# A change to a kernel

A Trainium2 kernel in Tile for eight cores. Each change is traced through the code before it is run; then its result is given, and at the end why.

## The inputs

From the reference program:

~~~python
kernel_name = 'mk_metaformer_d2_conv_nhwc256_r4_7118b2'
~~~

The reference program's inputs, by name, type and shape, before any split over the cores:

~~~text
x: bfloat16 [8, 56, 56, 64]
L0_conv_qkv_w: bfloat16 [192, 64]
L0_conv_qkv_b: bfloat16 [192]
L0_conv_lepe_w: bfloat16 [64, 1, 3, 3]
L0_conv_lepe_b: bfloat16 [64]
L0_conv_out_w: bfloat16 [64, 64]
L0_conv_out_b: bfloat16 [64]
L0_ffn_router_w: bfloat16 [8, 64]
L0_ffn_w1: bfloat16 [8, 64, 64]
L0_ffn_b1: bfloat16 [8, 64]
L0_ffn_w2: bfloat16 [8, 64, 64]
L0_ffn_b2: bfloat16 [8, 64]
L1_conv_kernel: bfloat16 [3, 3, 64, 64]
L1_ffn_gate_w: bfloat16 [64, 8]
L1_ffn_gate_b: bfloat16 [8]
L1_ffn_W1: bfloat16 [8, 64, 128]
L1_ffn_b1: bfloat16 [8, 128]
L1_ffn_W2: bfloat16 [8, 128, 64]
L1_ffn_b2: bfloat16 [8, 64]
~~~

## The kernel

This version passes the check below. Lines that stand in the diff are not repeated here, as marked.

~~~python
import numpy as np
from contextlib import ExitStack
from concourse import mybir
import concourse.bass as bass
F32 = mybir.dt.float32
BF = mybir.dt.bfloat16
F16 = mybir.dt.float16
U32 = mybir.dt.uint32
ALU = mybir.AluOpType
AF = mybir.ActivationFunctionType
AX = mybir.AxisListType
P, T, C = 112, 28, 64
NR = 49
HP = 58
GT = 448
def input_shard_spec():
# ... lines 17 to 37 stand in the diff
        tc.add_manual_dep(a.ins, b.ins.name, NOSYNC, reason="order")
    with ExitStack() as st:
        cp = st.enter_context(tc.sbuf_pool(name="cp", bufs=1))
        def load(shape, dt, src, name, eng=SP):
            t = cp.tile(shape, dt, name=name)
            eng.dma_start(out=t[:], in_=src)
            return t
        x = cp.tile([P, T, C], BF, name="x_bf")
        xsrc = ins["x"][:, :, :, :].flatten().rearrange("(t p c) -> p t c", p=P, t=T)
# ... lines 47 to 66 stand in the diff
        gw = cp.tile([65, 8], BF, name="gw")
        SP.dma_start(out=gw[0:64], in_=ins["L1_ffn_gate_w"][:, :])
        SP.dma_start(out=gw[64:65], in_=ins["L1_ffn_gate_b"][:].rearrange("(o e) -> o e", o=1))
        w1b = cp.tile([65, 8, 128], BF, name="w1b")
        SP.dma_start(out=w1b[0:64], in_=ins["L1_ffn_W1"][:, :, :].rearrange("e i o -> i e o"))
        SP.dma_start(out=w1b[64:65], in_=ins["L1_ffn_b1"][:, :].rearrange("(a e) o -> a e o", a=1))
        w2b = load([128, 8, 64], BF, ins["L1_ffn_W2"][:, :, :].rearrange("e h d -> h e d"), "w2b")
        b2b = load([8, 64], BF, ins["L1_ffn_b2"][:, :], "b2b")
        def h16(src, shape, name, eng=G):
# ... lines 76 to 150 stand in the diff
                sq = lnp.tile([P, 7, C], F32, name="sq", bufs=2)
                vr = lnp.tile([P, 7], F32, name="vr", bufs=2)
                V.tensor_reduce(sm[:], x[:, sl, :], AX.X, ALU.add)
                V.tensor_scalar(sm[:], sm[:], 1.0 / C, None, ALU.mult)
                V.tensor_tensor(out=xc[:], in0=x[:, sl, :], in1=sm[:].unsqueeze(2).broadcast_to([P, 7, C]), op=ALU.subtract)
                S.activation(sq[:], xc[:], AF.Square)
# ... lines 157 to 204 stand in the diff
            V.tensor_copy(bb[:], pB[:])
            V.tensor_scalar(nb3[:], bb[:], -3.0000015, None, ALU.mult)
# ... lines 207 to 240 stand in the diff
                SP.dma_start(out=kg[:, i, :], in_=kT[:, bass.ds(rv * 64, 64)])
                SP.dma_start(out=vg[(i % 2) * 64:(i % 2) * 64 + 64, i // 2, :, :], in_=va[:, bass.ds(rv, 1), :, :])
            kgs[r], vgs[r] = kg, vg
        def scores(u):
# ... lines 245 to 251 stand in the diff
            d["nm2"] = aw.tile([128, 2], F32, name="nm2", bufs=5)
            d["et"] = aw.tile([128, 2], F32, name="et", bufs=4)
            d["e"] = aw.tile([128, 2, 256], F32, name="e", bufs=6)
            U[u] = d
        def mx(u, it):
            for j in range(2):
                V.max(U[u]["mk"][:, j, it * 8:it * 8 + 8], U[u]["sp"][:, j, :])
        def sgn(u, it):
            d = U[u]
            sg = aw.tile([128, 2, 256], BF, name="sg", bufs=6)
            for j in range(2):
                S.activation(sg[:, j, :], d["sp"][:, j, :], AF.Sign, bias=d["mk"][:, j, it * 8 + 7:it * 8 + 8], scale=-1.0)
            d["sg"] = sg
        def acc(u):
            d = U[u]
            sg = d["sg"]
            for j in range(2):
                PE.matmul(d["sp"][:, j, :], bdiag[:, 2 * (u % 2) + j, :], sg[:, j, :], start=False, stop=True, skip_group_check=True)
        def first(u):
            d = U[u]
            mx(u, 0)
            V.tensor_scalar(d["nm"][:], d["mk"][:, :, 0], -1.0, None, ALU.mult)
            G.tensor_tensor(out=d["nm2"][:], in0=d["nm"][:], in1=nb3[:, 2 * (u % 2):2 * (u % 2) + 2], op=ALU.add)
            for j in range(2):
                S.activation(d["e"][:, j, :], d["sp"][:, j, :], AF.Exp, bias=d["nm"][:, j:j + 1])
            sgn(u, 0)
        def last(u):
            d = U[u]
            mx(u, 3)
            V.tensor_tensor(out=d["et"][:], in0=d["mk"][:, :, 31], in1=d["nm2"][:], op=ALU.add)
        def eexp(u):
            S.activation(U[u]["et"][:], U[u]["et"][:], AF.Exp)
        def mask(u, j):
            d = U[u]
            if j == 0:
                d["mm"] = aw.tile([128, 2, 256], F16, name="mm")
                d["pp"] = aw.tile([128, 2, 256], F16, name="pp", bufs=5)
            G.tensor_scalar(d["mm"][:, j, :], d["e"][:, j, :], d["et"][:, j:j + 1], None, ALU.is_ge)
            G.tensor_tensor(out=d["pp"][:, j, :], in0=d["mm"][:, j, :], in1=d["e"][:, j, :], op=ALU.mult)
        R = {}
        def ptr(r):
            pT = pss.tile([128, 2, 4, 128], F16, name="pT")
            for p in range(4):
                for hf in range(2):
                    PE.transpose(pT[:, hf, p, :], U[2 * r + p // 2]["pp"][:, p % 2, hf * 128:hf * 128 + 128], ident[:])
            U.pop(2 * r)
            U.pop(2 * r + 1)
            R[r] = [pT]
        def pcopy(r):
            pTs = aw.tile([128, 2, 4, 128], F16, name="pTs")
            V.tensor_copy(pTs[:], R[r][0][:])
            R[r].append(pTs)
        def pvm(r):
            g, k = divmod(r, 7)
            if k == 0:
                pog[g] = pw.tile([128, 7, 4, 17], F32, name="po")
            pv = pss.tile([128, 4, 17], F32, name="pT")
            for p in range(4):
                for hf in range(2):
                    PE.matmul(pv[:, p, :], R[r][1][:, hf, p, :], vgs[r][:, hf, p, :], start=(hf == 0), stop=(hf == 1))
            R[r].append(pv)
        def pvc(r):
            g, k = divmod(r, 7)
            V.tensor_copy(pog[g][:, k], R[r][2][:])
            R.pop(r)
        def norm(g):
            po = pog[g]
            rec = pw.tile([128, 7, 4, 1], F32, name="rec", bufs=1)
            V.reciprocal(rec[:], po[:, :, :, 16:17])
            o = pw.tile([128, 7, 4, 8], F16, name="o")
            for par in range(2):
                sl = slice(par * 64, par * 64 + 64)
                V.tensor_tensor(out=o[sl], in0=po[sl, :, :, par * 8:par * 8 + 8],
                                in1=rec[sl].broadcast_to([64, 7, 4, 8]), op=ALU.mult)
            oT = pss.tile([32, 7, 2, 64], F16, name="pst", bufs=2)
            for k in range(7):
                PE.transpose(oT[:, k].rearrange("c a q -> c (a q)"), o[:, k].rearrange("q p d -> q (p d)"), ident[:])
            yield 2
            aT = pw.tile([32, 7, 2, 64], F16, name="aT")
            S.copy(aT[:], oT[:])
            aTg[g] = aT
        def ln_tok(xT_, eps, src):
            pc = pss.tile([P, 4, C], F32, name="pst", bufs=2)
            for j in range(4):
                PE.matmul(pc[:, j, :], xT_[:, j * P:(j + 1) * P], cen[:])
            yield 2
            cc_ = pw.tile([P, 4, C], F32, name="cc_")
            V.tensor_copy(cc_[:], pc[:])
            sq = pw.tile([P, 4, C], F32, name="sq")
            S.activation(sq[:], cc_[:], AF.Square)
            yield 2
            vr = pw.tile([P, 4], F32, name="vr")
            V.tensor_reduce(vr[:], sq[:], AX.X, ALU.add)
            rs = rstd_(vr[:], eps, pw, 4)
            yield 3
            V.tensor_tensor(out=src[:], in0=cc_[:], in1=rs[:].unsqueeze(2).broadcast_to([P, 4, C]), op=ALU.mult)
        def transp4(src, dst, n=C):
            pt = pss.tile([n, 4, P], F16, name="pst", bufs=2)
            for j in range(4):
                PE.transpose(pt[:, j, :], src[:, j, :], ident[0:P, 0:P])
            yield 2
            S.copy(dst, pt[:].rearrange("c t p -> c (t p)"))
        def router(yT_, kk, rhs, renorm, res):
            pl = pss.tile([P, 4, 8], F32, name="pst", bufs=2)
            for j in range(4):
                PE.matmul(pl[:, j, :], yT_[0:kk, j * P:(j + 1) * P], rhs)
            sh = [P, 4, 8]
            def tl(name, shape=sh, dt=F32):
                return pw.tile(shape, dt, name=name)
            lg, e1, e2, l2, ex = tl("lg"), tl("e1"), tl("e2"), tl("l2"), tl("ex")
            m1, z, p1, p2, d2 = (tl(n, [P, 4]) for n in ("m1", "z", "p1", "p2", "d2"))
            cw = tl("cw", sh, F16)
            def bc(a):
                return a[:].unsqueeze(2).broadcast_to(sh)
            yield 3
            V.tensor_copy(lg[:], pl[:])
            V.tensor_reduce(m1[:], lg[:], AX.X, ALU.max)
            V.tensor_tensor(out=ex[:], in0=lg[:], in1=bc(m1), op=ALU.subtract)
            V.tensor_scalar(e1[:], ex[:], 0.0, None, ALU.is_ge)
            S.activation(ex[:], ex[:], AF.Exp)
            yield 2
            V.scalar_tensor_tensor(out=l2[:], in0=e1[:], scalar=-2.0, in1=ex[:], op0=ALU.mult, op1=ALU.add)
            V.tensor_reduce(z[:], ex[:], AX.X, ALU.add)
            V.tensor_reduce(d2[:], l2[:], AX.X, ALU.max)
            V.reciprocal(p1[:], z[:])
            V.tensor_tensor(out=e2[:], in0=l2[:], in1=bc(d2), op=ALU.is_equal)
            if renorm:
                V.scalar_tensor_tensor(out=z[:], in0=d2[:], scalar=1.0, in1=p1[:], op0=ALU.add, op1=ALU.mult)
                yield 1
                V.tensor_tensor(out=p2[:], in0=d2[:], in1=p1[:], op=ALU.mult)
                V.tensor_scalar(z[:], z[:], 1e-12, None, ALU.max)
                V.reciprocal(z[:], z[:])
                V.tensor_tensor(out=p1[:], in0=p1[:], in1=z[:], op=ALU.mult)
                V.tensor_tensor(out=p2[:], in0=p2[:], in1=z[:], op=ALU.mult)
            else:
                V.tensor_tensor(out=p2[:], in0=d2[:], in1=p1[:], op=ALU.mult)
            yield 1
            V.tensor_tensor(out=e1[:], in0=e1[:], in1=bc(p1), op=ALU.mult)
            V.tensor_tensor(out=e2[:], in0=e2[:], in1=bc(p2), op=ALU.mult)
            V.tensor_tensor(out=cw[:], in0=e1[:], in1=e2[:], op=ALU.add)
            cwT = pw.tile([8, GT], F16, name="cwT", bufs=4)
            yield from transp4(cw, cwT[:], 8)
            cd = dr.tile([8, GT], F16, name="cd", bufs=4)
            SP.dma_start(out=cd[:], in_=cwT[:])
            res.append((cwT, cd))
        def stA(g):
            while lock:
                yield 1
            lock.append(1)
            px = pss.tile([64, GT], F32, name="pacc")
            for k in range(9):
                PE.matmul(px[:], at[:, k, :], vTs[:, 8 * g + k // 3:8 * g + k // 3 + 8, k % 3:k % 3 + 56],
                          start=(k == 0), stop=False, skip_group_check=True)
                if k % 2 == 1:
                    yield 1
            for j in range(4):
                PE.matmul(px[:, j * P:(j + 1) * P], x[:, 4 * g + j, :], identb[0:P, 0:P], start=False, stop=False, skip_group_check=True)
            yield from norm(g)
            for par in range(2):
                PE.matmul(px[:], woTp[:, par, :], aTg[g][:, :, par, :].rearrange("c wr (hp wp) -> c hp wr wp", wp=8),
                          start=False, stop=(par == 1), skip_group_check=True)
            yield 2
            x1 = pw.tile([64, GT], F16, name="x1", bufs=3)
            S.activation(x1[:], px[:], AF.Identity, bias=bcol[:])
            lock.clear()
            y = pw.tile([P, 4, C], F16, name="yA")
            yield from ln_tok(x1, 1e-5, y)
            yT = yTa[g % 3]
            yield from transp4(y, yT[0:64, :])
            res = []
            yield from router(yT, 64, rwT[:], True, res)
            cwT, cd = res[0]
            cb = pw.tile([128, 4, GT], F16, name="cbA")
            for two in range(2):
# ... lines 426 to 463 stand in the diff
            yield from transp4(z, zTs[:, 1 + 8 * g:9 + 8 * g, 1:57])
        def stC(g):
            while lock:
                yield 1
            lock.append(1)
            px = pss.tile([64, GT], F32, name="pacc")
            for k in range(9):
                PE.matmul(px[:], kb[:, k, :], zTs[:, 8 * g + k // 3:8 * g + k // 3 + 8, k % 3:k % 3 + 56],
                          start=(k == 0), stop=False)
                if k % 2 == 1:
                    yield 1
            PE.matmul(px[:], ident[0:64, 0:64], x2g[g][:], start=False, stop=True)
            yield 2
            x3 = pw.tile([64, GT], F16, name="x3", bufs=3)
            S.copy(x3[:], px[:])
            lock.clear()
            y = pw.tile([P, 4, C], F16, name="yC")
            yield from ln_tok(x3, 1e-5, y)
            yT = yTb[g % 3]
            yield from transp4(y, yT[0:64, :])
            res = []
            yield from router(yT, 65, gw_h[:], False, res)
            cwT, cd = res[0]
# ... lines 487 to 502 stand in the diff
        LA = 4
        active, wins = [], []
        def pump():
            for ent in list(active):
                ent[1] -= 1
                while ent[1] <= 0:
                    n = next(ent[0], None)
                    if n is None:
                        active.remove(ent)
                        break
# ... lines 513 to 519 stand in the diff
                gather(r)
            scores(0)
            for s in range(NU + 9):
                g, k = divmod(s, 14)
                if s % 2 == 0 and s // 2 + LA < NR:
# ... lines 525 to 535 stand in the diff
                if ok(s - 4):
                    mask(s - 4, 0)
                if ok(s):
                    first(s)
                if ok(s - 3):
                    last(s - 3)
                    eexp(s - 3)
                if ok(s + 1):
                    scores(s + 1)
                pump()
                wpump(3)
                if ok(s):
                    acc(s)
                if not odd and 0 <= rr - 1 < NR:
                    pvc(rr - 1)
                if okr and odd:
                    pcopy(rr)
                pump()
                if ok(s - 4):
                    mask(s - 4, 1)
                if ok(s - 2):
                    mx(s - 2, 2)
                    sgn(s - 2, 2)
                    acc(s - 2)
                if okr and not odd:
                    ptr(rr)
                pump()
                wpump(5)
                if ok(s - 1):
                    mx(s - 1, 1)
                    sgn(s - 1, 1)
                    acc(s - 1)
                if okr and odd:
                    pvm(rr)
                pump()
# ... lines 571 to 587 stand in the diff
~~~

## The check

Each version is built for the chip and then run in the instruction-level simulator with its race detector on. The run must end, and the outputs must be finite and agree with the reference within bounds. A version can fail by a data race, a semaphore race, a deadlock, NaN or inf, wrong values, a read of memory that it has not written, or a refusal by the build. The simulator fills memory that was never written with NaN and refuses most reads of bytes that still belong to an earlier tile. Tile gives a tile its slot at its first write; tiles of one tag take their slots in the order in which the code first writes them, while other ready work may be reordered; a deadlock over slots is found when the kernel is built.

## Change 1, to the kernel above

~~~diff
--- before.py
+++ after.py
@@ -17,21 +17,25 @@
     return {"x": (("core_a", "core_b", "hbm"), None, None, None)}
 def _consts():
     ident = np.eye(128, dtype=np.float16)
-    hm = np.zeros((64, 4), np.float32)
+    hmr = np.zeros((65, 2, 2, 64), np.float16)
     ee = np.zeros((64, 4, 128), np.float32)
+    pool = np.zeros((P, 7), np.float16)
     for h in range(8):
-        hm[h * 8:(h + 1) * 8, h % 4] = 1.0
+        hmr[:, (h % 4) % 2, (h % 4) // 2, h * 8:(h + 1) * 8] = 0.125
         ee[h * 8:(h + 1) * 8, h // 2, (h % 2) * 64:(h % 2) * 64 + 64] = 1.0
+    for p in range(P):
+        pool[p, (p % 56) // 8] = 1.0
     cen = (np.eye(64) - np.ones((64, 64)) / 64).astype(np.float16)
-    return ident, hm, ee, cen
+    return ident, hmr, ee, cen, pool
 def kernel(tc, ins, outs):
     nc = tc.nc
     out = outs[0]
     V, S, G, PE, SP = nc.vector, nc.scalar, nc.gpsimd, nc.tensor, nc.sync
-    ident_n, hm_n, ee_n, cen_n = _consts()
+    ident_n, hm_n, ee_n, cen_n, pool_n = _consts()
     c_ident = nc.inline_tensor(ident_n, name="c_ident")
     c_hm = nc.inline_tensor(hm_n, name="c_hm")
     c_ee = nc.inline_tensor(ee_n, name="c_ee")
+    c_pool = nc.inline_tensor(pool_n, name="c_pool")
     c_cen = nc.inline_tensor(cen_n, name="c_cen")
     NOSYNC = mybir.DependencyInfo(mybir.DependencyClass.NoSync, mybir.DependencyReason.DATA)
     def after(a, b):
@@ -47,20 +51,22 @@
         for g in range(4):
             (SP, S)[g % 2].dma_start(out=x[:, g * 7:g * 7 + 7, :], in_=xsrc[:, g * 7:g * 7 + 7, :])
         ident = load([128, 128], F16, c_ident[:, :], "ident")
-        wqkv = load([64, 3, 64], BF, ins["L0_conv_qkv_w"][:, :].rearrange("(w o) c -> o w c", o=64), "wqkv")
+        wqkv = load([64, 3, 64], BF, ins["L0_conv_qkv_w"][:, :].rearrange("(w o) c -> o w c", o=64), "wqkv", S)
         wqT_b = cp.tile([65, 3, 64], BF, name="wqT_b")
-        SP.dma_start(out=wqT_b[64:65, :, :], in_=ins["L0_conv_qkv_b"][:].rearrange("(o w c) -> o w c", o=1, w=3))
-        hm = load([64, 4], F32, c_hm[:, :], "hm")
-        ee32 = load([64, 4, 128], F32, c_ee[:, :, :], "ee32")
+        S.dma_start(out=wqT_b[64:65, :, :], in_=ins["L0_conv_qkv_b"][:].rearrange("(o w c) -> o w c", o=1, w=3))
+        poolm = load([P, 7], F16, c_pool[:, :], "poolm")
+        hmr = load([65, 2, 2, 64], F16, c_hm[:, :, :, :], "hmr", S)
+        bq = load([64, 2], BF, ins["L0_conv_qkv_b"][0:128].rearrange("(w o) -> o w", o=64), "bq")
+        ee32 = load([64, 4, 128], F32, c_ee[:, :, :], "ee32", S)
+        wo = load([64, 64], BF, ins["L0_conv_out_w"][:, :], "wo")
+        lw = load([64, 9], BF, ins["L0_conv_lepe_w"][:, :, :, :].rearrange("c a h w -> c (a h w)"), "lw", S)
+        lb = load([64, 1], BF, ins["L0_conv_lepe_b"][:].rearrange("(c o) -> c o", o=1), "lb")
+        ob = load([64, 1], BF, ins["L0_conv_out_b"][:].rearrange("(c o) -> c o", o=1), "ob", S)
         cen = load([64, 64], F16, c_cen[:, :], "cen")
-        wo = load([64, 64], BF, ins["L0_conv_out_w"][:, :], "wo")
-        lw = load([64, 9], BF, ins["L0_conv_lepe_w"][:, :, :, :].rearrange("c a h w -> c (a h w)"), "lw")
-        lb = load([64, 1], BF, ins["L0_conv_lepe_b"][:].rearrange("(c o) -> c o", o=1), "lb")
-        ob = load([64, 1], BF, ins["L0_conv_out_b"][:].rearrange("(c o) -> c o", o=1), "ob")
-        rw = load([8, 64], BF, ins["L0_ffn_router_w"][:, :], "rw")
+        rw = load([8, 64], BF, ins["L0_ffn_router_w"][:, :], "rw", S)
         w1a = cp.tile([65, 8, 64], BF, name="w1a")
         SP.dma_start(out=w1a[0:64], in_=ins["L0_ffn_w1"][:, :, :].rearrange("e i o -> i e o"))
-        SP.dma_start(out=w1a[64:65], in_=ins["L0_ffn_b1"][:, :].rearrange("(a e) o -> a e o", a=1))
+        S.dma_start(out=w1a[64:65], in_=ins["L0_ffn_b1"][:, :].rearrange("(a e) o -> a e o", a=1))
         w2a = load([128, 4, 64], BF, ins["L0_ffn_w2"][:, :, :].rearrange("(p two) h d -> (two h) p d", two=2), "w2a")
         b2a = load([8, 64], BF, ins["L0_ffn_b2"][:, :], "b2a")
         kw = load([64, 9, 64], BF, ins["L1_conv_kernel"][:, :, :, :].rearrange("a b i o -> i (a b) o"), "kw")
@@ -76,75 +82,42 @@
             t = cp.tile(shape, F16, name=name)
             eng.tensor_copy(t[:], src[:])
             return t
-        wqkv_h = h16(wqkv, [64, 3, 64], "wqkv_h", V)
-        wo_h = h16(wo, [64, 64], "wo_h")
-        wo_p = cp.tile([64, 2, 4, 8], F16, name="wo_p")
-        G.tensor_copy(wo_p[:], wo[:].rearrange("o (p two d) -> o two p d", two=2, d=8))
-        rw_h = h16(rw, [8, 64], "rw_h")
-        w1a_h = h16(w1a, [65, 8, 64], "w1a_h")
-        w2a_h = h16(w2a, [128, 4, 64], "w2a_h")
-        b2a_h = h16(b2a, [8, 64], "b2a_h")
-        gw_h = h16(gw, [65, 8], "gw_h")
-        w1b_h = h16(w1b, [65, 8, 128], "w1b_h")
-        w2b_h = h16(w2b, [128, 8, 64], "w2b_h")
-        b2b_h = h16(b2b, [8, 64], "b2b_h")
-        lw_f = cp.tile([64, 9], F32, name="lw_f")
-        G.tensor_copy(lw_f[:], lw[:])
-        lb_h = h16(lb, [64, 1], "lb_h")
-        identb = cp.tile([128, 128], BF, name="identb")
-        G.tensor_copy(identb[:], ident[:])
-        kb = cp.tile([64, 9, 64], F16, name="kb")
-        G.tensor_scalar(kb[:], kw[:], 0.0, 2.0, ALU.is_ge, ALU.mult)
-        G.tensor_scalar(kb[:], kb[:], -1.0, None, ALU.add)
         mhalf = cp.tile([128, T], F32, name="mhalf")
         G.memset(mhalf[:], -0.5)
+        phalf = cp.tile([64, 2], F32, name="phalf")
+        G.memset(phalf[:], 0.5)
+        wqkv_h = h16(wqkv, [64, 3, 64], "wqkv_h", V)
         wqT = cp.tile([65, 3, 64], F16, name="wqT")
+        wqm = cp.tile([65, 2, 2, 64], F16, name="wqm")
+        wkd = cp.tile([65, 2, 64], F16, name="wkd")
         wqTf = cp.tile([65, 2, 64], F32, name="wqTf")
-        woT = cp.tile([64, 64], F16, name="woT")
-        woTp = cp.tile([32, 2, 64], F16, name="woTp")
-        rwT = cp.tile([64, 8], F16, name="rwT")
-        at = cp.tile([64, 9, 64], F16, name="at")
-        bcol = cp.tile([64, 1], F32, name="bcol")
         bdiag = cp.tile([128, 4, 128], BF, name="bdiag")
         nb3 = cp.tile([128, 4], F32, name="nb3")
         vT = cp.tile([64, HP * HP], F16, name="vT")
-        V.memset(vT[:], 0.0)
         vTs = vT[:].rearrange("c (h w) -> c h w", w=HP)
         zT = cp.tile([64, HP * HP], F16, name="zT")
-        G.memset(zT[:], 0.0)
         zTs = zT[:].rearrange("c (h w) -> c h w", w=HP)
-        kT = cp.tile([64, NR * 64], F16, name="kT")
-        qm = cp.tile([64, NR, 4, 64], F16, name="qm")
+        kT = cp.tile([128, NR * 64], F16, name="kT")
+        qm = cp.tile([128, NR, 2, 64], F16, name="qm")
         va = cp.tile([64, NR, 4, 17], F16, name="va")
-        G.memset(va[:, :, :, 16:17], 1.0)
         idx = cp.tile([NR, 8], U32, name="idx")
         def rstd_(var, eps, pool, n):
             rs = pool.tile([P, n], F32, name="rs")
             G.tensor_scalar(rs[:], var, 1.0 / C, eps, ALU.mult, ALU.add)
             G.tensor_tensor(out=rs[:], in0=rs[:], in1=mhalf[0:P, 0:n], op=ALU.pow)
             return rs
-        with tc.psum_pool(name="ps1", bufs=2) as ps, tc.sbuf_pool(name="lnp", bufs=1) as lnp:
-            for w in range(3):
-                pt = ps.tile([64, 64], F16, name="ptw")
-                PE.transpose(pt[:], wqkv_h[:, w, :], ident[0:64, 0:64])
-                V.tensor_copy(wqT[0:64, w, :], pt[:])
-            V.tensor_copy(wqT[64:65], wqT_b[64:65])
-            V.tensor_copy(wqTf[:], wqT[:, 0:2, :])
-            pt = ps.tile([64, 64], F16, name="ptw")
-            PE.transpose(pt[:], wo_h[:], ident[0:64, 0:64])
-            S.copy(woT[:], pt[:])
-            for par in range(2):
-                pt = ps.tile([32, 64], F16, name="ptw")
-                PE.transpose(pt[:], wo_p[:, par].rearrange("o p d -> o (p d)"), ident[0:64, 0:64])
-                S.copy(woTp[:, par, :], pt[:])
-            pt = ps.tile([64, 8], F16, name="ptw")
-            PE.transpose(pt[:], rw_h[:], ident[0:8, 0:8])
-            S.copy(rwT[:], pt[:])
+        with tc.psum_pool(name="ps1", bufs=1) as ps, tc.sbuf_pool(name="lnp", bufs=1) as lnp:
+            def ptw(shape, dt=F16):
+                return ps.tile(shape, dt, name="ptw", bufs=2)
+            def pqt(shape, dt=F32):
+                return ps.tile(shape, dt, name="pq", bufs=3)
+            pxr = ps.tile([64, NR], F32, name="pxr")
             xn = lnp.tile([P, T, C], F16, name="xn")
             xR = lnp.tile([65, NR, 64], F16, name="xR")
             G.memset(xR[64:65], 1.0)
-            qT = lnp.tile([64, NR * 64], F16, name="qT")
-            for g in range(4):
+            xr = lnp.tile([65, NR], F32, name="xr")
+            G.memset(xr[64:65, :], 64.0)
+            def ln1(g):
                 sl = slice(g * 7, g * 7 + 7)
                 sm = lnp.tile([P, 7], F32, name="sm", bufs=2)
                 xc = lnp.tile([P, 7, C], F32, name="xc", bufs=2)
@@ -157,48 +130,75 @@
                 V.tensor_reduce(vr[:], sq[:], AX.X, ALU.add)
                 rs = rstd_(vr[:], 1e-6, lnp, 7)
                 V.tensor_tensor(out=xn[:, sl, :], in0=xc[:], in1=rs[:].unsqueeze(2).broadcast_to([P, 7, C]), op=ALU.mult)
-            xr = lnp.tile([65, NR], F32, name="xr")
-            G.memset(xr[64:65, :], 64.0)
-            qa = lnp.tile([64, 7, 2], F32, name="qa")
-            for hr in range(7):
-                pt = ps.tile([64, 4, P], F16, name="ptp")
-                for j in range(4):
-                    PE.transpose(pt[:, j, :], xn[:, hr * 4 + j, :], ident[0:P, 0:P])
-                S.copy(xR[0:64, hr * 7:hr * 7 + 7, :].rearrange("c wr (hp wp) -> c hp wr wp", wp=8),
-                       pt[:].rearrange("c t p -> c (t p)").rearrange("c (hp wr wp) -> c hp wr wp", hp=8, wp=8))
-                reg = xR[:, hr * 7:hr * 7 + 7, :]
-                V.tensor_reduce(xr[0:64, hr * 7:hr * 7 + 7], reg[0:64], AX.X, ALU.add)
-                for which, dst in ((0, qT), (1, kT)):
-                    pq = ps.tile([64, GT], F32, name="pq")
-                    PE.matmul(pq[:], wqT[:, which, :], reg)
-                    S.copy(dst[:, hr * GT:(hr + 1) * GT], pq[:])
-                    V.tensor_reduce(qa[:, hr, which:which + 1], dst[:, hr * GT:(hr + 1) * GT], AX.X, ALU.max,
-                                    apply_absolute_value=True)
-                for h in range(4):
-                    V.tensor_scalar(qm[:, hr * 7:hr * 7 + 7, h, :], qT[:, hr * GT:(hr + 1) * GT].rearrange("c (r q) -> c r q", q=64),
-                                    hm[:, h:h + 1], 0.125, ALU.mult, ALU.mult)
-                pv = ps.tile([64, 7, 64], F32, name="pq")
-                for wr in range(7):
-                    PE.matmul(pv[:, wr, :], reg[:, wr], wqT[:, 2, :])
-                S.copy(va[:, hr * 7:hr * 7 + 7, :, 0:16], pv[:].rearrange("q r (p c) -> q r p c", c=16))
+            for g in range(4):
+                ln1(g)
+                if g == 0:
+                    for w in range(3):
+                        pt = ptw([64, 64])
+                        PE.transpose(pt[:], wqkv_h[:, w, :], ident[0:64, 0:64])
+                        S.copy(wqT[0:64, w, :], pt[:])
+                    V.tensor_copy(wqT[64:65], wqT_b[64:65])
+                    V.tensor_copy(wqTf[:], wqT[:, 0:2, :])
+                    for jj in range(2):
+                        V.tensor_tensor(out=wqm[:, jj], in0=wqT[:, 0:1, :].broadcast_to([65, 2, 64]), in1=hmr[:, jj], op=ALU.mult)
+                    V.tensor_copy(wkd[:], wqT[:, 1:2, :].broadcast_to([65, 2, 64]))
+            for t in range(T):
+                hr = t // 4
+                PE.matmul(pxr[:, hr * 7:hr * 7 + 7], xn[:, t, :], poolm[:], start=(t % 4 == 0), stop=(t % 4 == 3))
+            V.tensor_copy(xr[0:64], pxr[:])
             qr = lnp.tile([64, 2, NR], F32, name="qr")
             for w in range(2):
-                pr = ps.tile([64, NR], F32, name="pq")
+                pr = ptw([64, NR], F32)
                 PE.matmul(pr[:], wqTf[:, w, :], xr[:])
                 V.tensor_scalar(qr[:, w, :], pr[:], 1.0 / 64, None, ALU.mult)
-            pa = ps.tile([NR, NR], F32, name="pq")
+            pa = ptw([NR, NR], F32)
             PE.matmul(pa[:], qr[:, 0, :], qr[:, 1, :])
             ar = lnp.tile([NR, NR], F32, name="ar")
             V.tensor_copy(ar[:], pa[:])
             am = lnp.tile([NR, 8], F32, name="am")
             V.max(am[:], ar[:])
             V.max_index(idx[:], am[:], ar[:])
+            ev = [0]
+            def evac(dst, src):
+                ev[0] += 1
+                if ev[0] % 2:
+                    S.copy(dst, src)
+                else:
+                    V.tensor_copy(dst, src)
+            for hr in range(7):
+                rs_ = slice(hr * 7, hr * 7 + 7)
+                pt = ps.tile([64, 4, P], F16, name="ptp", bufs=2)
+                for j in range(4):
+                    PE.transpose(pt[:, j, :], xn[:, hr * 4 + j, :], ident[0:P, 0:P])
+                evac(xR[0:64, rs_, :].rearrange("c wr (hp wp) -> c hp wr wp", wp=8),
+                     pt[:].rearrange("c t p -> c (t p)").rearrange("c (hp wr wp) -> c hp wr wp", hp=8, wp=8))
+                reg = xR[:, rs_, :]
+                pq = pqt([128, GT])
+                PE.matmul(pq[:], wkd[:], reg)
+                evac(kT[:, hr * GT:(hr + 1) * GT], pq[:])
+                pv = pqt([64, 7, 64])
+                for wr in range(7):
+                    PE.matmul(pv[:, wr, :], reg[:, wr], wqT[:, 2, :])
+                evac(va[:, rs_, :, 0:16], pv[:].rearrange("q r (p c) -> q r p c", c=16))
+                for jj in range(2):
+                    pq = pqt([128, GT])
+                    PE.matmul(pq[:], wqm[:, jj], reg)
+                    evac(qm[:, rs_, jj, :], pq[:].rearrange("c (r q) -> c r q", q=64))
+            G.memset(va[:, :, :, 16:17], 1.0)
+            wsq = lnp.tile([64, 2, 64], F32, name="wsq")
+            V.tensor_tensor(out=wsq[:], in0=wqkv[:, 0:2, :], in1=wqkv[:, 0:2, :], op=ALU.mult)
             qx = lnp.tile([64, 2], F32, name="qx")
-            V.tensor_reduce(qx[:], qa[:].rearrange("c g k -> c k g"), AX.X, ALU.max)
+            V.tensor_reduce(qx[:], wsq[:], AX.X, ALU.add)
+            G.tensor_tensor(out=qx[:], in0=qx[:], in1=phalf[:], op=ALU.pow)
+            bn = lnp.tile([64, 2], F32, name="bn")
+            V.tensor_scalar(bn[:], bq[:], -1.0, None, ALU.mult)
+            V.tensor_tensor(out=bn[:], in0=bn[:], in1=bq[:], op=ALU.max)
+            V.tensor_scalar(qx[:], qx[:], 8.05, None, ALU.mult)
+            V.tensor_tensor(out=qx[:], in0=qx[:], in1=bn[:], op=ALU.add)
             qp = lnp.tile([64, 1], F32, name="qp")
             V.tensor_tensor(out=qp[:], in0=qx[:, 0:1], in1=qx[:, 1:2], op=ALU.mult)
-            V.tensor_scalar(qp[:], qp[:], 0.255, 1e-6, ALU.mult, ALU.add)
-            pB = ps.tile([128, 4], F32, name="pq")
+            V.tensor_scalar(qp[:], qp[:], 0.2525, 1e-6, ALU.mult, ALU.add)
+            pB = ptw([128, 4], F32)
             for p in range(4):
                 PE.matmul(pB[:, p:p + 1], ee32[:, p, :], qp[:])
             bb = lnp.tile([128, 4], BF, name="bb")
@@ -207,34 +207,76 @@
             bbf = lnp.tile([128, 4], F32, name="bbf")
             V.tensor_copy(bbf[:], bb[:])
             for p in range(4):
-                V.tensor_scalar(bdiag[:, p, :], identb[:], bbf[:, p:p + 1], None, ALU.mult)
+                V.tensor_scalar(bdiag[:, p, :], ident[:], bbf[:, p:p + 1], None, ALU.mult)
+            wo_h = h16(wo, [64, 64], "wo_h")
+            wo_p = cp.tile([64, 2, 4, 8], F16, name="wo_p")
+            G.tensor_copy(wo_p[:], wo[:].rearrange("o (p two d) -> o two p d", two=2, d=8))
+            rw_h = h16(rw, [8, 64], "rw_h")
+            lw_f = cp.tile([64, 9], F32, name="lw_f")
+            G.tensor_copy(lw_f[:], lw[:])
+            lb_h = h16(lb, [64, 1], "lb_h")
+            identb = cp.tile([128, 128], BF, name="identb")
+            G.tensor_copy(identb[:], ident[:])
+            woT = cp.tile([64, 64], F16, name="woT")
+            woTp = cp.tile([32, 2, 64], F16, name="woTp")
+            rwT = cp.tile([64, 8], F16, name="rwT")
+            at = cp.tile([64, 9, 64], F16, name="at")
+            bcol = cp.tile([64, 1], F32, name="bcol")
+            pt = ptw([64, 64])
+            PE.transpose(pt[:], wo_h[:], ident[0:64, 0:64])
+            S.copy(woT[:], pt[:])
+            for par in range(2):
+                pt = ptw([32, 64])
+                PE.transpose(pt[:], wo_p[:, par].rearrange("o p d -> o (p d)"), ident[0:64, 0:64])
+                S.copy(woTp[:, par, :], pt[:])
+            pt = ptw([64, 8])
+            PE.transpose(pt[:], rw_h[:], ident[0:8, 0:8])
+            S.copy(rwT[:], pt[:])
+            pb = ptw([64, 1], F32)
+            PE.matmul(pb[:], woT[:], lb_h[:])
+            V.tensor_tensor(out=bcol[:], in0=pb[:], in1=ob[:], op=ALU.add)
+            for ts_, eng in ((vTs, G), (zTs, G)):
+                eng.memset(ts_[:, 0:1, :], 0.0)
+                eng.memset(ts_[:, HP - 1:HP, :], 0.0)
+                eng.memset(ts_[:, :, 0:1], 0.0)
+                eng.memset(ts_[:, :, HP - 1:HP], 0.0)
             for hr in range(7):
-                pq = ps.tile([64, GT], F32, name="pq")
+                pq = pqt([64, GT])
                 PE.matmul(pq[:], wqT[:, 2, :], xR[:, hr * 7:hr * 7 + 7, :].rearrange("c wr (hp wp) -> c hp wr wp", wp=8))
                 S.copy(vTs[:, 1 + 8 * hr:9 + 8 * hr, 1:57], pq[:].rearrange("c (h w) -> c h w", w=56))
             for k in range(9):
                 G.tensor_scalar(at[:, k, :], woT[:], lw_f[:, k:k + 1], None, ALU.mult)
-            pb = ps.tile([64, 1], F32, name="pq")
-            PE.matmul(pb[:], woT[:], lb_h[:])
-            V.tensor_tensor(out=bcol[:], in0=pb[:], in1=ob[:], op=ALU.add)
+        def wpad(src, w, name):
+            t = cp.tile([128, 8, w], F16, name=name)
+            G.memset(t[64:128], 0.0)
+            G.tensor_copy(t[0:65], src[:])
+            return t
+        w1a_h = wpad(w1a, 64, "w1a_h")
+        w2a_h = h16(w2a, [128, 4, 64], "w2a_h")
+        b2a_h = h16(b2a, [8, 64], "b2a_h")
+        gw_h = h16(gw, [65, 8], "gw_h")
+        kb = cp.tile([64, 9, 64], F16, name="kb")
+        G.tensor_scalar(kb[:], kw[:], 0.0, 2.0, ALU.is_ge, ALU.mult)
+        G.tensor_scalar(kb[:], kb[:], -1.0, None, ALU.add)
+        w1b_h = wpad(w1b, 128, "w1b_h")
+        w2b_h = h16(w2b, [128, 8, 64], "w2b_h")
+        b2b_h = h16(b2b, [8, 64], "b2b_h")
         xo = cp.tile([P, 7, 4, C], BF, name="xo")
         yTa, yTb = [], []
-        for i in range(3):
-            ta = cp.tile([65, GT], F16, name="yTa%d" % i)
+        for i in range(6):
+            ta = cp.tile([128, GT], F16, name="yT%d" % i)
+            G.memset(ta[64:128], 0.0)
             G.memset(ta[64:65], 1.0)
-            yTa.append(ta)
-            tb = cp.tile([65, GT], F16, name="yTb%d" % i)
-            G.memset(tb[64:65], 1.0)
-            yTb.append(tb)
+            (yTa, yTb)[i % 2].append(ta)
         pss = st.enter_context(tc.psum_pool(name="pss", bufs=1))
         aw = st.enter_context(tc.sbuf_pool(name="aw", bufs=2))
         pw = st.enter_context(tc.sbuf_pool(name="pw", bufs=2))
         dr = st.enter_context(tc.tile_pool(name="dr", bufs=2, space=bass.MemoryType.DRAM))
         NU = 98
         lock = []
-        kgs, vgs, U, pog, aTg, x1g, x2g, x3g, cwA, cwB = ({} for _ in range(10))
+        kgs, vgs, U, pog, aTg, x1g, x2g, x3g, cwA, cwB, xfg = ({} for _ in range(11))
         def gather(r):
-            kg = aw.tile([64, 4, 64], F16, name="kg", bufs=5)
+            kg = aw.tile([128, 4, 64], F16, name="kg", bufs=5)
             vg = aw.tile([128, 2, 4, 17], F16, name="vg", bufs=8)
             for i in range(4):
                 rv = SP.value_load(idx[r:r + 1, i:i + 1], min_val=0, max_val=NR - 1)
@@ -245,7 +287,8 @@
             r, b = divmod(u, 2)
             d = {"sp": pss.tile([128, 2, 256], F32, name="sp", bufs=4)}
             for j in range(2):
-                PE.matmul(d["sp"][:, j, :], qm[b * 32:b * 32 + 32, r, 2 * j:2 * j + 2, :], kgs[r][b * 32:b * 32 + 32],
+                PE.matmul(d["sp"][:, j, :], qm[64 * j + b * 32:64 * j + b * 32 + 32, r, :, :],
+                          kgs[r][64 * j + b * 32:64 * j + b * 32 + 32],
                           start=(j == 0), stop=True, skip_group_check=True)
             d["mk"] = aw.tile([128, 2, 32], F32, name="mk", bufs=5)
             d["nm"] = aw.tile([128, 2], F32, name="nm", bufs=5)
@@ -426,38 +469,59 @@
                 SP.dma_start(out=cb[two * 64:two * 64 + 64],
                             in_=cd[:].rearrange("(u two) n -> two u n", two=2)[two].unsqueeze(0).broadcast_to([64, 4, GT]))
             x1g[g], cwA[g] = x1, (cwT, cb)
-        def moe_core(nu, w1f, w2, b2, yT, cws, resid, fin):
-            cwT, cb = cws
-            while lock:
-                yield 1
-            lock.append(1)
-            pa = pss.tile([64, GT], F32, name="pacc")
+        def window(stages):
+            seq = []
+            for mk_ in stages:
+                d = mk_()
+                seq += [(d, u) for u in range(d["nu"])]
+            n = len(seq)
             ph, hT, hs = {}, {}, {}
-            for u in range(nu + 3):
-                if u < nu:
-                    ph[u] = pss.tile([128, GT], F32, name="pst", bufs=2)
-                    PE.matmul(ph[u][:], w1f(u), yT[:])
-                if u == 0:
-                    for i, rr in enumerate(resid):
-                        PE.matmul(pa[:], ident[0:64, 0:64], rr, start=(i == 0), stop=False)
-                    PE.matmul(pa[:], b2[:], cwT[:], start=False, stop=False)
-                v = u - 1
-                if 0 <= v < nu:
+            for i in range(n + 3):
+                if i < n:
+                    d, u = seq[i]
+                    ph[i] = pss.tile([128, GT], F32, name="pst", bufs=2)
+                    PE.matmul(ph[i][:], d["w1"](u), d["yT"][:])
+                v = i - 1
+                if 0 <= v < n:
                     hT[v] = pw.tile([128, GT], F16, name="hT", bufs=4)
                     S.activation(hT[v][:], ph[v][:], AF.Gelu)
-                v = u - 3
+                v = i - 3
                 if 0 <= v:
+                    d, u = seq[v]
+                    if u == 0:
+                        while lock:
+                            yield 1
+                        lock.append(1)
+                        d["pa"] = pss.tile([64, GT], F32, name="pacc")
+                        for q, rr in enumerate(d["resid"]):
+                            PE.matmul(d["pa"][:], ident[0:64, 0:64], rr, start=(q == 0), stop=False)
+                        PE.matmul(d["pa"][:], d["b2"][:], d["cwT"][:], start=False, stop=False)
                     hs[v] = pw.tile([128, GT], F16, name="hs", bufs=3)
-                    V.tensor_tensor(out=hs[v][:], in0=hT[v][:], in1=cb[:, v, :], op=ALU.mult)
-                    PE.matmul(pa[:], w2[:, v, :], hs[v][:], start=False, stop=(v == nu - 1))
+                    V.tensor_tensor(out=hs[v][:], in0=hT[v][:], in1=d["cb"][:, u, :], op=ALU.mult)
+                    PE.matmul(d["pa"][:], d["w2"][:, u, :], hs[v][:], start=False, stop=(u == d["nu"] - 1))
+                    if u == d["nu"] - 1:
+                        V.tensor_copy(d["dst"][:], d["pa"][:])
+                        lock.clear()
                 yield 1
-            fin(pa)
-            lock.clear()
         def stB(g):
-            x2 = pw.tile([64, GT], F16, name="x2", bufs=4)
-            x2g[g] = x2
-            yield from moe_core(4, lambda u: w1a_h[:, 2 * u:2 * u + 2, :], w2a_h, b2a_h, yTa[g % 3], cwA[g],
-                                [x1g[g][:], yTa[g % 3][0:64, :]], lambda pa: S.copy(x2[:], pa[:]))
+            def f():
+                x2g[g] = pw.tile([64, GT], F16, name="x2", bufs=4)
+                return dict(nu=4, w1=lambda u: w1a_h[:, 2 * u:2 * u + 2, :], w2=w2a_h, b2=b2a_h, yT=yTa[g % 3],
+                            cwT=cwA[g][0], cb=cwA[g][1], resid=[x1g[g][:], yTa[g % 3][0:64, :]], dst=x2g[g])
+            return f
+        def stD(g):
+            def f():
+                xfg[g] = pw.tile([64, GT], F16, name="xf")
+                return dict(nu=8, w1=lambda u: w1b_h[:, u, :], w2=w2b_h, b2=b2b_h, yT=yTb[g % 3],
+                            cwT=cwB[g][0], cb=cwB[g][1], resid=[x3g[g][:]], dst=xfg[g])
+            return f
+        def stE(g):
+            pt = pss.tile([P, 4, C], F16, name="pst", bufs=2)
+            xv = xfg[g][:].rearrange("c (p j) -> c j p", j=4)
+            for j in range(4):
+                PE.transpose(pt[:, j, :], xv[:, j, :], ident[0:64, 0:64])
+            yield 2
+            V.tensor_copy(xo[:, g], pt[:])
         def stB2(g):
             z = pw.tile([P, 4, C], F16, name="yB")
             yield from ln_tok(x2g[g], 1e-6, z)
@@ -487,16 +551,6 @@
             cb = pw.tile([128, 8, GT], F16, name="cbB")
             SP.dma_start(out=cb[:], in_=cd[:].unsqueeze(0).broadcast_to([128, 8, GT]))
             x3g[g], cwB[g] = x3, (cwT, cb)
-        def stD(g):
-            xf = pw.tile([64, GT], F16, name="xf")
-            yield from moe_core(8, lambda u: w1b_h[:, u, :], w2b_h, b2b_h, yTb[g % 3], cwB[g], [x3g[g][:]],
-                                lambda pa: S.copy(xf[:], pa[:]))
-            pt = pss.tile([P, 4, C], F16, name="pst", bufs=2)
-            xv = xf[:].rearrange("c (p j) -> c j p", j=4)
-            for j in range(4):
-                PE.transpose(pt[:, j, :], xv[:, j, :], ident[0:64, 0:64])
-            yield 2
-            V.tensor_copy(xo[:, g], pt[:])
         def run(*gens):
             for gn in gens:
                 yield from gn
@@ -513,7 +567,7 @@
                     ent[1] = n
         def wpump(n):
             for _ in range(n):
-                while wins and next(wins[0], 0) == 0:
+                if wins and next(wins[0], None) is None:
                     wins.pop(0)
         with tc.manual_schedule():
             for r in range(LA):
@@ -525,11 +579,11 @@
                     gather(s // 2 + LA)
                 ok = lambda u: 0 <= u < NU
                 if k == 2 and g >= 2:
-                    wins += [stB(g - 2)] + ([stD(g - 4)] if g >= 4 else [])
+                    wins.append(window([stB(g - 2)] + ([stD(g - 4)] if g >= 4 else [])))
                 if k == 7 and g >= 1:
                     active.append([stA(g - 1), 1])
                 if k == 3 and g >= 2:
-                    active.append([run(stB2(g - 2), *([stC(g - 3)] if g >= 3 else [])), 1])
+                    active.append([run(stB2(g - 2), *([stE(g - 4)] if g >= 4 else []), *([stC(g - 3)] if g >= 3 else [])), 1])
                 odd = s % 2
                 rr = (s - 6) // 2 if not odd else (s - 7) // 2
                 okr = 0 <= rr < NR
@@ -571,17 +625,32 @@
                 wpump(99)
             while active:
                 pump()
-        order = [stB(6), stD(4), stB2(6), stC(5), stC(6), stD(5), stD(6)]
-        for gn in order:
-            for _ in gn:
-                pass
-        with tc.sbuf_pool(name="fin", bufs=1) as fp:
-            every = fp.tile([P, 8, 7, 4 * C], BF, name="every")
-            with tc.collective(replica_groups=[list(range(8))], shared_outs=[every[:]], sems=1) as cc:
+        pieces = [(0, 4), (4, 5), (5, 7)]
+        evs = [cp.tile([P, 8, b - a, 4 * C], BF, name="ev%d" % a) for a, b in pieces]
+        ov = out[:, :, :, :].rearrange("b h w c -> b (h w c)").rearrange("b (g p f) -> b p g f", g=7, p=P)
+        def send(i):
+            a, b = pieces[i]
+            ev = evs[i]
+            with tc.collective(replica_groups=[list(range(8))], shared_outs=[ev[:]], sems=1) as cc:
                 (recv,) = cc.sems
-                cc.remote_dma_broadcast_einops(every[:].rearrange("p r g f -> p r (g f)"), xo[:].rearrange("p g j c -> p (g j c)"),
+                cc.remote_dma_broadcast_einops(ev[:].rearrange("p r g f -> p r (g f)"),
+                                               xo[:, a:b].rearrange("p g j c -> p (g j c)"),
                                                remote_sem=recv, repeat="R p f -> S p R f")
-                cc.wait_inc(recv, 16, acquire=[every[:]])
-            ov = out[:, :, :, :].rearrange("b h w c -> b (h w c)").rearrange("b (g p f) -> b p g f", g=7, p=P)
-            for b in range(8):
-                (SP, S)[b % 2].dma_start(out=ov[b], in_=every[:, b])
+                cc.wait_inc(recv, 16, acquire=[ev[:]])
+            for r in range(8):
+                (SP, S)[r % 2].dma_start(out=ov[r, :, a:b], in_=ev[:, r])
+        def drain(*gens):
+            gens = list(gens)
+            while gens:
+                for gn in list(gens):
+                    if next(gn, None) is None:
+                        gens.remove(gn)
+        send(0)
+        with tc.manual_schedule(engines={mybir.EngineType.Activation}):
+            drain(window([stB(6), stD(4)]))
+            drain(stB2(6), stE(4))
+            drain(stC(5), stC(6))
+            drain(window([stD(5), stD(6)]))
+            drain(stE(5), stE(6))
+        send(1)
+        send(2)
~~~

### Trace

1. The diff, in order.
 - Constants: `hm` becomes `hmr` [65,2,2,64] F16; `pool` [112,7] is new.
 - Loads are spread over SP and S; `poolm` and `bq` are added.
 - Setup: `wqm`, `wkd` and `phalf` are new; `kT` and `qm` grow to 128 partitions; most weight casts move later.
 - Pool `ps1`: tags `ptw` 2, `pq` 3, `ptp` 2, `pxr` 1. `xr` now comes from matmuls.
 - `evac` alternates S and V; the q/k bound comes from weight norms.
 - `vT`/`zT`: border-only memsets.
 - `wpad` and `yT`: padded to 128 partitions.
 - `kg`: 128 partitions; `scores`: operands start at `64 * j + b * 32`.
 - `moe_core` becomes `window`; `stD` splits off `stE`; `wpump` is changed.
 - Tail: `drain`, and three collectives over `evs`.

2. PSUM in `ps1`. 2+3+2+1 = 8 banks, exactly the eight that exist. `pq` [128,448] F32 is 1792 B and `ptp` is 896 B, each within one bank. After it, `pss` has `sp` 4, `pst` 2, and `pT` and `pacc` at one each, again 8. Both fit.

3. `pxr`. At t=0, `start` is true and columns 0:7 are written; t=1..3 accumulate. At t=4, a start clears the bank's bits while columns 7:14 begin. Does that spoil columns 0:7? Only bits are cleared, not data, and that group ended at t=3. The last trip, t=27, closes columns 42:49. `poolm` sends p to `(p % 56) // 8`, the region column, and `t // 4` is the region row. Row 64 of `xr` is set to 64.0, so `1.0 / 64` gives the bias weight 1. Correct.

4. First writers. `wqT[0:64]` is written by `S.copy` and `wqT[64:65]` by V before `wqTf`, `wqm` and `wkd` read all 65 rows. `hmr` and `poolm` are loaded before use. `identb` is now made late, and `bdiag` reads `ident` instead; `stA` reads `identb` afterwards. For `vTs`, rows 0 and 57 and columns 0 and 57 are cleared, and rows 1..56 by columns 1..56 are filled over hr=0..6, so every element is written. `zTs` gets its interior from `stB2`.

5. Head mapping. For head h within a group of four, `hmr[:, (h % 4) % 2, (h % 4) // 2, ...]` puts 0.125 at jj=h%2, i=h//2. `wqm[:, jj]` as stationary has M=128, partition 64*i+c. So `qm[64*j+c, r, jj]` is head 2j+jj, which is the old `2 * j:2 * j + 2`. `wkd` repeats k in both halves, and `kg[:, i, :]` copies 128 partitions. The arithmetic is right.

6. `scores`. The lines are
 `PE.matmul(d["sp"][:, j, :], qm[64 * j + b * 32:64 * j + b * 32 + 32, r, :, :],` with `start=(j == 0)`.
 `sp` is [128,2,256] F32: 2*256*4 = 2048 B, one bank, all four quadrants. For u=0 (b=0), j=0 reads partitions 0..31 and j=1 reads 64..95. For u=1, they read 32..63 and 96..127. For u=97, r=48 and b=1, again 32 and 96. Before the change both j used the start `b * 32`, one row tile.
 Question: does anything keep the two matmuls apart? They write disjoint columns, 0..255 and 256..511, of the same bank and quadrants. The Trainium skill's TensorE page takes the row tile from the operands' start partition and says matmuls in distinct row groups run concurrently, starting about 4 ns apart. Its PSUM page says that two TensorE writes from different row tiles of one tiling mode into one bank and quadrant collide, at disjoint columns too by the bank × quadrant rule, and that software must synchronise them.
 Nothing stands between the j=0 and j=1 matmuls. Tile gives two TensorE instructions in one bank queue order only, and that does not suffice across row tiles; the safe form gives each row tile its own PSUM tile. Here both share `d["sp"]`. Does in-order completion close this? No: ordered completion still leaves overlapping writes of 256 columns each. This stays open as a PSUM bank conflict, on the first call, `scores(0)`.

7. `acc` after `scores`. It uses all 128 rows of `bdiag` and follows V and S reads of `sp`, so it is dependent on finished score matmuls. No second conflict there.

8. Padding. `wpad` zeros 64:128, then copies 0:65. `yT` zeros 64:128, sets row 64 to 1, and `transp4` writes 0:64. A K=128 product therefore adds zeros beyond row 64. Start partitions 0 and 64 are legal. Closed.

9. `window` timing. It is appended at k=2; `wpump(3)` and `wpump(5)` give 8 nexts per s. `stB` has nu=4, and its last unit falls at i=6, the seventh next, where `V.tensor_copy(d["dst"][:], d["pa"][:])` is issued. `stB2` first reads `x2g` in the first pump of k=3, after eight nexts. Could the lock eat the spare? `stC` takes it around k=6 and `stA` after k=7 for roughly eight pumps, four per s, so it is free by the next k=2. The `stD` copy is at i=14, the fifteenth next, within k=3; `stE` follows at least nine pumps of `stB2`, so about k=5. Closed.

10. Slots. At i=3 the window may wait on `lock` holding `ph[3]`, with `ph[2]`'s Gelu already issued. One `pst` is held across a yield, as `moe_core` did. `xf` has two slots; the final window creates `xfg[5]` and `xfg[6]` after `stE(4)` read `xfg[4]`. Two interleaved `stC` hold at most two tiles of each two-slot tag and one `pst` each. `pacc` is passed on by `lock`. No cycle is found. The loop around `wpump(99)` is left out.

11. Bound. `wsq` summed over c, power 0.5, times 8.05 plus |b| bounds each projection of a normalised row of norm at most 8. It is looser than the measured maximum, so separation by `bdiag` still holds, and the 1.5e-6 slack in `-3.0000015` scales with it.

12. Tail. `evs` total 8*(4+1+2)*256*2 = 28672 B, the same as `every`, while `qm` shrinks by 12544 B. `send(0)` reads `xo[:, 0:4]`, written by `stE(0)` to `stE(3)` in the main loop; `send(1)` and `send(2)` follow `stE(4)` to `stE(6)`. Each has its own `recv` and `ev`. How successive collectives reuse semaphores is not printed and is not charged.

13. Weighing. Values, first writes, slots and space close. The one open fault is step 6: unsynchronised row tiles writing one `sp` bank, repeated for all 98 units and met before any output. It does not depend on the schedule, since the two matmuls are neighbours on the queue. The forecast is a PSUM bank conflict; the doubt is whether the simulator treats concurrent row tiles as such.

Verdict before the run: it fails with a data race (chance of passing: 30 in 100).

### Result

The version failed with a data race.

~~~text
concourse.bass_interp.WorkerRaceCondition: Worker process crashed during simulation: 1 (exit code 1), 2 (exit code 1), 3 (exit code 1), 4 (exit code 1), 5 (exit code 1), 6 (exit code 1), 7 (exit code 1), 8 (exit code 1)
Worker 1 raised bass_rust.PsumBankConflict: PSUM bank conflict (core 0): PE WRITE(sp_789) and the earlier PE WRITE(sp_789) both use PSUM bank 0, partitions 0-31, and nothing orders them: the earlier instruction is PE instruction #291 and engine PE is only synchronized with PE instructions through #289. PSUM collision: two Tensor Engine matmuls from different row tiles (stationary operands at SBUF partitions 0 and 64, tiling mode 32x128) write the same PSUM bank quadrant (partitions 0-127 and 0-127) without ordering. The PE array runs different row tiles of one tiling mode concurrently; on trn2 [cut]
Prior Instruction I-790 :  PE Matmult wait:S[Activation_88]>=36 out=[dt.float32@sp_789_set:[[512, 128], [1, 256]]] in=[dt.float16@kg_605_set:[[256, 32], [1, 256]], dt.float16@qm_162_set:[[6272, 32], [1, 128]]] start_tensor_calc=True stop_tensor_calc=True tile_size=(32, 128) tile_position=(0, 0) ldweights=False  layer=timed_kernel
Current Instruction I-791 :  PE Matmult out=[dt.float32@sp_789_set+256:[[512, 128], [1, 256]]] in=[dt.float16@kg_605_set+16384:[[256, 32], [1, 256]], dt.float16@qm_162_set+401408:[[6272, 32], [1, 128]]] start_tensor_calc=False stop_tensor_calc=True tile_size=(32, 128) tile_position=(64, 0) ldweights=False  update:S[PE_88]+=2 layer=timed_kernel
Prior Instruction Traceback:
File "kernel.py", line 575, in kernel
scores(0)
File "kernel.py", line 290, in scores
PE.matmul(d["sp"][:, j, :], qm[64 * j + b * 32:64 * j + b * 32 + 32, r, :, :],
~~~

## Trying a fix

Step 6 found it: `sp_789` is unit 0's `sp`, PE #291 (I-790) is j=0 at partition 0, I-791 is j=1 at partition 64, PE known finished only through #289. The message is cut after "on trn2". All eight `pss` banks are taken, so j=1 must wait for j=0.

~~~diff
--- before.py
+++ after.py
@@ -287,9 +287,11 @@
             r, b = divmod(u, 2)
             d = {"sp": pss.tile([128, 2, 256], F32, name="sp", bufs=4)}
+            d["mk"] = aw.tile([128, 2, 32], F32, name="mk", bufs=5)
             for j in range(2):
                 PE.matmul(d["sp"][:, j, :], qm[64 * j + b * 32:64 * j + b * 32 + 32, r, :, :],
                           kgs[r][64 * j + b * 32:64 * j + b * 32 + 32],
                           start=(j == 0), stop=True, skip_group_check=True)
-            d["mk"] = aw.tile([128, 2, 32], F32, name="mk", bufs=5)
+                if j == 0:
+                    V.max(d["mk"][:, 0, 0:8], d["sp"][:, 0, :])
             d["nm"] = aw.tile([128, 2], F32, name="nm", bufs=5)
             d["nm2"] = aw.tile([128, 2], F32, name="nm2", bufs=5)
@@ -298,5 +300,5 @@
             U[u] = d
         def mx(u, it):
-            for j in range(2):
+            for j in range(1 if it == 0 else 0, 2):
                 V.max(U[u]["mk"][:, j, it * 8:it * 8 + 8], U[u]["sp"][:, j, :])
         def sgn(u, it):
~~~

The j=0 maximum moves between the two matmuls. V waits for the first product, and the j=1 write waits for V's read of that bank, so the row tiles cannot overlap. The values read are the same. At most four `mk` tiles live in five slots, and no space is added. The risk is a fault in the long main loop or the three collectives that the stop at `scores(0)` hid. Chance of passing: 66 in 100.

The patched version passed the check.

The pass confirms that the read of `sp` between the two matmuls orders them; the patched version was not run on a chip. It cures the fault and gives up the overlap of the two row tiles. "j=1 must wait for j=0" is too strong: one row tile for both j would also do, since TensorE queue order is enough there. The two hunks on `mx` and the early `mk` were not tested alone.

## Why change 1 failed

The deciding rule is in the message and on the Trainium skill's PSUM page: matmuls from different row tiles of one mode run concurrently, and two of them may not write one bank quadrant unordered, even at disjoint columns. Before the change both j read `b * 32:b * 32 + 32`, one row tile, and that protected the shared bank.

A chip would be harmed too (not run): the PSUM page measured error 1004 for such writes at four or more fp32 columns, and here there are 256.

The trace in hindsight. The forecast was right, by the right cause, which step 6 found. The result settles step 13's doubt, "whether the simulator treats concurrent row tiles as such": it does.

Two steps misread `wpump(99)`, without touching the forecast. It is line 571, directly after the printed `pump()` and at the same indent, so it runs in every trip of `for s in range(NU + 9)`. Step 10 is wrong that its loop is left out. Step 9 is wrong that each s gives 8 nexts: there are up to 99 more, so with the lock free the `stD` copy falls in k=2 and not in k=3. The order that step 9 argues for only becomes safer.

Step 12 left open the semaphores of successive collectives. The patch leaves `send` and the tail as they were, and the patched version passed, so the check finds no fault in the three collectives. No run names a second fault.

To carry over. When a change moves a matmul operand to another start partition, list which matmuls still write the same PSUM bank and quadrant: sharing that was safe within one row tile needs separate banks, separate quadrants, a real wait or an explicit drain once the row tiles of two matmuls of one tiling mode differ.
